# A change to a kernel

A Trainium2 kernel in raw Bass. Each change is traced through the code before it is run; then its result is given, and at the end why.

## The inputs

From the reference program:

~~~python
kernel_name = 'mk_early_fusion_d1_tok_img768_r4_2cabc1'
~~~

The reference program's inputs, by name, type and shape:

~~~text
x: float32 [8, 3, 96, 96]
txt: float32 [8, 512, 192]
L0_tok_W: float32 [192, 768]
L0_tok_b: float32 [192]
L0_attn_Wq: float32 [192, 192]
L0_attn_Wk: float32 [192, 192]
L0_attn_Wv: float32 [192, 192]
L0_attn_Wo: float32 [192, 192]
L0_attn_gammas: float32 [3]
L0_attn_gn_weight: float32 [192]
L0_attn_gn_bias: float32 [192]
L0_ffn_router_w: float32 [16, 192]
L0_ffn_w1: float32 [192, 3072]
L0_ffn_w2: float32 [3072, 192]
~~~

## The kernel

This version passes the check below. Parts that the changes do not touch are left out, as marked.

~~~python
from contextlib import ExitStack
import concourse.bass as bass
from concourse import mybir
F32 = mybir.dt.float32
F32R = mybir.dt.float32r
ALU = mybir.AluOpType
ACT = mybir.ActivationFunctionType
AX = mybir.AxisListType
P = 128
B = 8
D = 192
IMG = 36
TXT = 512
L = IMG + TXT
NT = -(-L // P)
LAST = L - (NT - 1) * P
HALF = L // 2
H = 3
HD = D // H
KT = 6
# ... lines 21 to 25 left out
WIDTH = [LX - I * P for I in range(NT)]
OFF = [sum(WIDTH[:I]) for I in range(NT)]
PW = sum(WIDTH)
E = 16
EW = [128] * 8 + [256] * 8
TILE_E = [e for e in range(E) for _ in range(EW[e] // P)]
NW = len(TILE_E)
LAST_OF = [max(k for k in range(NW) if TILE_E[k] == e) for e in range(E)]
TOPK = 8
W1_SHARE = NW * P // B
# ... lines 36 to 46 stand in the diff
    ctx = ExitStack()
    phase_a, staging = ExitStack(), ExitStack()
    def sb(name, shape, dt=F32, scope=ctx):
        return scope.enter_context(nc.sbuf_tensor(name, shape, dt))
    def sem(name):
        return ctx.enter_context(nc.semaphore(name))
    with ctx:
        h = sb("h", [P, B, NT, D])
        ident = sb("ident", [P, P])
        ct = sb("ct", [E, L])
        ps = ctx.enter_context(nc.psum_tensor("ps", [P, 8, 512], F32))
        psf = ps[:, :, :].rearrange("p b n -> p (b n)")
        def sg(name, shape, dt=F32):
            return sb(name, shape, dt, staging)
        aw_raw = sg("aw_raw", [P, 2, AW])
        pat, tokw = sg("pat", [P, KT, B * IMG]), sg("tokw", [P, KT, D])
# ... lines 63 to 67 left out
        w1_hi, w1_lo = sb("w1_hi", [P, 2, NW * P], F32R), sb("w1_lo", [P, 2, NW * P], F32R)
        w_raw = sb("w_raw", [P, W2_PART * 256])
        w1_raw = w_raw[:, 0:2 * W1_SHARE].rearrange("p (c n) -> p c n", c=2)
        w2_first = w_raw[:, :].rearrange("p (k n) -> p k n", k=W2_PART)
        def sa(name, shape, dt=F32):
            return sb(name, shape, dt, phase_a)
        decay = sa("decay", [P, H, L])
        xn = sa("xn", [P, NT, 256])
        xa_hi, xa_lo, xb = sa("xa_hi", [P, LX], F32R), sa("xa_lo", [P, LX], F32R), sa("xb", [P, LX], F32R)
        q01_hi, q01_lo = sa("q01_hi", [P, L], F32R), sa("q01_lo", [P, L], F32R)
        k01_hi, k01_lo = sa("k01_hi", [P, L], F32R), sa("k01_lo", [P, L], F32R)
        q2 = sa("q2", [P, L], F32R)
        k2_hi, k2_lo = sa("k2_hi", [P, L], F32R), sa("k2_lo", [P, L], F32R)
# ... lines 81 to 90 left out
        ot = sa("ot", [P, 2, L])
        y = sa("y", [P, 3, L], F32R)
        y01_hi, y01_lo, y2 = y[:, 0, :], y[:, 1, :], y[:, 2, :]
        x2 = sa("x2", [P, 3, L], F32R)
        lt = sa("lt", [E, NT * P])
# ... lines 96 to 106 left out
        gst, gmv, gtot = sa("gst", [P, 2, 12]), sa("gmv", [P, 2, 2]), sa("gtot", [P, 2, 2])
        gvar, grstd = sa("gvar", [P, 2]), sa("grstd", [P, 2])
        gscale, gshift, gtmp = sa("gscale", [P, 2]), sa("gshift", [P, 2]), sa("gtmp", [P, 2])
        gsub = sa("gsub", [P, 2])
        lmax, lsub, lexp = sa("lmax", [P, NT]), sa("lsub", [P, NT, E]), sa("lexp", [P, NT, E])
        top, left = sa("top", [P, NT, TOPK]), sa("left", [P, NT, E])
# ... lines 113 to 132 stand in the diff
        decay_built, decay_stored, ld_decay = sem("decay_built"), sem("decay_stored"), sem("ld_decay")
        aw_hi_ready, aw_lo_ready = sem("aw_hi_ready"), sem("aw_lo_ready")
        emb_done, emb_copied, embt_done, embt_copied = sem("emb_done"), sem("emb_copied"), sem("embt_done"), sem("embt_copied")
        ln1_var, ln1_rstd, ln1_normed, xn_ready = sem("ln1_var"), sem("ln1_rstd"), sem("ln1_normed"), sem("xn_ready")
        ln2_rstd, ln2_normed = sem("ln2_rstd"), sem("ln2_normed")
        xt_done, xt_ext, xt_hi, xt_lo = sem("xt_done"), sem("xt_ext"), sem("xt_hi"), sem("xt_lo")
        qk_done, qk_hi, qk_lo = sem("qk_done"), sem("qk_hi"), sem("qk_lo")
        v_done, v_copied = sem("v_done"), sem("v_copied")
        s_done, decayed, nm_ready = sem("s_done"), sem("decayed"), sem("nm_ready")
        exp_done, den_ready, probs_ready = sem("exp_done"), sem("den_ready"), sem("probs_ready")
        probs_scaled = sem("probs_scaled")
        pt_done, pt_copied = sem("pt_done"), sem("pt_copied")
        o_done, o_copied = sem("o_done"), sem("o_copied")
        gn_part, gn_sum, gn_var = sem("gn_part"), sem("gn_sum"), sem("gn_var")
        y_coeff, y_hi, y_lo = sem("y_coeff"), sem("y_hi"), sem("y_lo")
        wo_done, wo_added, ln2_var, xn2_ready = sem("wo_done"), sem("wo_added"), sem("ln2_var"), sem("xn2_ready")
        first_normed, last_normed = sem("first_normed"), sem("last_normed")
        x2t_done, x2_hi, x2_lo, x2_stored = sem("x2t_done"), sem("x2_hi"), sem("x2_lo"), sem("x2_stored")
        lg_done, lt_copied, lgn_done, l_sub, l_exp = sem("lg_done"), sem("lt_copied"), sem("lgn_done"), sem("l_sub"), sem("l_exp")
        comb_ready, ct_done, ct_copied, ct_stored = sem("comb_ready"), sem("ct_done"), sem("ct_copied"), sem("ct_stored")
        phase = sem("phase")
        tick = {n: sem(f"tick_{n}") for n in ("dve", "pool", "pe")}
        ld_w1, ld_w2, w1_split = sem("ld_w1"), sem("ld_w2"), sem("w1_split")
        w2_hi_ready, w2_lo_ready, w2_split = sem("w2_hi_ready"), sem("w2_lo_ready"), sem("w2_split")
        ld_x2, ld_gate = sem("ld_x2"), [sem(f"ld_gate{i}") for i in range(4)]
# ... lines 158 to 163 stand in the diff
        def iterations(eng, body):
            body(0, tail=False, router=False, more=True)
            body(1, tail=True, router=False, more=True)
            with eng.Fori(2, B - 1) as b:
                body(b, tail=True, router=True, more=True)
            body(B - 1, tail=True, router=True, more=False)
# ... lines 170 to 172 left out
        def tokens(ap, b, I):
            return ap[:rows(I), bass.ds(b, 1), I, :].rearrange("p a d -> p (a d)")
        @block.sync
        def _(sp):
            def load_h(b0, b1, s):
                src = txt[b0:b1]
                sp.dma_start(h[IMG:P, b0:b1, 0, :], src[:, 0:P - IMG, :].rearrange("b p d -> p b d")).then_inc(s, 16)
                for I in range(1, NT - 1):
                    lo = I * P - IMG
                    sp.dma_start(h[:, b0:b1, I, :], src[:, lo:lo + P, :].rearrange("b p d -> p b d")).then_inc(s, 16)
                sp.dma_start(h[0:LAST, b0:b1, NT - 1, :], src[:, TXT - LAST:TXT, :].rearrange("b p d -> p b d")).then_inc(s, 16)
            sp.dma_start(gam[:, :], gammas.partition_broadcast(P)).then_inc(ld_gam, 16)
            for i in range(2):
                part = slice(i * KT // 2, (i + 1) * KT // 2)
                sp.dma_start(pat[:, part, :], patches[:, part, :]).then_inc(ld_pat[i], 16)
                sp.dma_start(tokw[:, part, :], tok_w[:, part, :]).then_inc(ld_pat[i], 16)
# ... lines 189 to 194 left out
            sp.dma_start(gnb[:, :], gn_b).then_inc(ld_gn, 16)
            sp.wait_ge(decay_built, 1)
            sp.dma_start(decay_rows.rearrange("h (p l) -> p h l", l=DECAY_L), drow[:, :, :]).then_inc(decay_stored, 16)
            sp.wait_ge(decay_stored, 16)
            shifted = decay_rows[:, 127:127 + P * (DECAY_L - 1)].rearrange("h (p l) -> p h l", l=DECAY_L - 1)
# ... lines 200 to 215 stand in the diff
                    sp.dma_start(w1_raw, w1[:, :, bass.ds((b + 1) * W1_SHARE, W1_SHARE)]).then_inc(ld_w1, 16)
                else:
                    sp.dma_start(w2_first, w2[:, 0:W2_PART, :]).then_inc(ld_w2, 16)
# ... lines 219 to 224 stand in the diff
            sp.wait_ge(x2_stored, CREDIT + 16 * (B - 2))
            load_x2(0)
            sp.wait_ge(ld_w2, 16)
            sp.dma_start(w2_others[:, :, :], w2[:, W2_PART:NW, :]).then_inc(ld_w2, 16)
            load_x2(1)
# ... lines 230 to 267 stand in the diff
            pool.drain()
            pool.affine_select(out=ident[:, :], in_=ident[:, :], compare_op=ALU.not_equal, fill=1.0,
                               base=0, pattern=[[-1, P]], channel_multiplier=1).then_inc(consts, 1)
            pool.memset(zeros[:, :], 0.0)
            pool.memset(neg_half[:, :], -0.5).then_inc(consts, 1)
# ... lines 273 to 275 left out
            for t in (0, 1):
                for I in range(1, NT):
                    at = OFF[I] + WIDTH[I] - (NT - 1)
                    last = pool.memset(sc[t][:, at:at + I], 0.0)
# ... lines 280 to 285 left out
            pool.memset(head_mean[0:HD, 0:HD], 1.0 / HD)
            pool.memset(head_mean[HD:P, HD:P], 1.0 / HD)
            pool.drain()
            def rstd_of(b, var_sem, rs, m2, ve, nmean, ready):
# ... lines 290 to 293 left out
                pool.tensor_tensor(nmean[:, :], nmean[:, :], rs[:, :], ALU.mult).then_inc(ready, 1)
            def twice(normed, n, dst, ready):
                pool.wait_ge(normed, n)
                apart(pool, "pool")
                pool.tensor_copy(dst[:, :, D:256], dst[:, :, P:D]).then_inc(ready, 1)
            def halve_w1(b):
                pool.wait_ge(ld_w1, nth(b, 16, 16))
                apart(pool, "pool")
                if isinstance(b, int) and b == 0:
# ... lines 303 to 305 left out
                cols = bass.ds(b * W1_SHARE, W1_SHARE)
                for c in range(2):
                    pool.tensor_copy(w1_hi[:, c, cols], w1_raw[:, c, :])
                pool.drain()
                for c in range(2):
                    last = pool.tensor_tensor(w1_lo[:, c, cols], w1_raw[:, c, :], w1_hi[:, c, cols], ALU.subtract)
# ... lines 312 to 342 left out
            for q in range(1, NW // W2_PART):
                part = slice(q * W2_PART, (q + 1) * W2_PART)
                src = w2_others[:, (q - 1) * W2_PART:q * W2_PART, :]
# ... lines 346 to 352 left out
        def _(sc_eng):
            a = sc_eng
            def copy(dst, src):
                return a.activation(dst, src, ACT.Copy)
            a.wait_ge(ld_aw, 16)
            copy(aw_hi[:, :, :], aw_raw[:, :, :]).then_inc(aw_hi_ready, 1)
            a.wait_ge(emb_done, 1)
            a.activation(emb[:, 0, :], ps[:, 0, 0:B * IMG], ACT.Identity, bias=tokb[:, 0:1])
            a.activation(emb[0:HD, 1, :], ps[0:HD, 1, 0:B * IMG], ACT.Identity, bias=tokb[0:HD, 1:2]).then_inc(emb_copied, 1)
# ... lines 362 to 368 left out
            def x_hi(b, c):
                a.wait_ge(xt_ext, nth(b, 2, c + 1))
                copy((xa_hi, xb)[c][:, :], psf[:, 1024 * c:1024 * c + LX]).then_inc(xt_hi, 1)
# ... lines 372 to 381 left out
            def qk_round(b, tiles):
                for i, (dst, bank) in enumerate(((q01_hi, 6), (k01_hi, 4), (q2, 0), (k2_hi, 2))):
# ... lines 384 to 386 left out
                    copy(two(dst[:, :]), halves(bank)).then_inc(qk_hi, 1)
            def v_copy(b, parts):
                for i, (bank, t0, n) in enumerate(((5, 0, 2), (4, 2, 2), (3, 4, 1))):
# ... lines 390 to 393 left out
                    src = ps[:r, bank, 0:256 * n].rearrange("p (t d) -> p t d", t=n)
                    copy(v[:r, t0:t0 + n, 0:HD], src[:, :, 0:HD])
                    copy(v[:r, t0:t0 + n, P + HD:3 * P], src[:, :, HD:256]).then_inc(v_copied, 1)
# ... lines 397 to 425 left out
            def o_copy(b, i):
# ... lines 427 to 431 left out
                copy(ot[:, i, 512:L], ps[:, 7, tail:tail + LAST]).then_inc(o_copied, 1)
# ... lines 433 to 440 left out
            def x2_round(t, bank, dst):
                a.wait_ge(x2t_done, nth(t, 3, 1))
                if dst is x2:
                    a.wait_ge(x2_stored, CREDIT + 16 * t)
                copy(dst[:, 0, 512:L], ps[:, bank, X2_AT:X2_AT + LAST])
                copy(dst[:, 2, 512:L], ps[:, bank, X2_AT + 64:X2_AT + 64 + LAST]).then_inc(x2_hi, 1)
                a.wait_ge(x2t_done, nth(t, 3, 2))
                copy(dst[:, 0, 0:512], ps[:, 6, :]).then_inc(x2_hi, 1)
                a.wait_ge(x2t_done, nth(t, 3, 3))
                copy(dst[:, 2, 0:512], ps[:, 7, :]).then_inc(x2_hi, 1)
            def logits_copy(t, bank):
                a.wait_ge(lg_done, nth(t, 1, 1))
                copy(lt[:, 0:L].rearrange("p (a n) -> p a n", a=2), ps[0:E, bank:bank + 2, 0:HALF]).then_inc(lt_copied, 1)
# ... lines 454 to 456 left out
            def comb_copy(t, bank):
                a.wait_ge(ct_done, nth(t, 1, 1))
                a.wait_ge(ct_stored, CREDIT + 16 * t)
                copy(ct[:, 0:512], ps[0:E, bank, :])
                copy(ct[:, 512:L], ps[0:E, bank + 1, 0:LAST]).then_inc(ct_copied, 1)
            def body(b, tail, router, more):
# ... lines 463 to 504 left out
                if not more:
                    exps(b, 2, (1, 2, 3, 4))
                if more:
                    x_hi(b + 1, 0)
                if router:
                    comb_copy(u, 4 if more else 0)
                if more:
                    x_hi(b + 1, 1)
                    exps(b, 2, (1, 2, 3, 4))
            def drain(t, u):
                scale_probs(t)
                pt_copy(t, 2)
                o_copy(t, 1)
                for i in range(2):
                    y_round(t, i)
                    y_whole(t, i)
                norm_apply(u, rstdb, nmrb, ln2_rstd, xn2, ln2_normed)
                x2_round(u, 4, x2)
                norm_apply(t, rstdb, nmrb, ln2_rstd, xn2, last_normed, range(DVE_TILES, NT))
                logits_copy(u, 0)
                x2_round(t, 4, y)
                logits_exp(u)
                logits_copy(t, 6)
                logits_exp(t)
                comb_copy(u, 4)
                a.activation(zero_score[0][:, :], nm[0][:, :], ACT.Gelu_apprx_tanh)
                comb_copy(t, 6)
            for s in (x2_stored, ct_stored, ct_copied):
                a.sem_inc(s, CREDIT)
            norm_apply(0, rstd, nmr, ln1_rstd, xn, first_normed, range(DVE_TILES, NT))
            x_hi(0, 0)
            x_hi(0, 1)
            iterations(a, body)
            drain(B - 1, B - 2)
            end_of_phase_a(a)
# ... lines 540 to 581 stand in the diff
            dve.drain()
            dve.memset(drow[:, :, 127:128], 1.0)
            dve.wait_ge(ld_gam, 16)
            for hh in range(H):
                dve.tensor_copy(drow[:, hh, 128:129], gam[:, hh:hh + 1])
            n = 1
            while n < L - 1:
                m = min(n, L - 1 - n)
                dve.drain()
                for hh in range(H):
                    last = dve.tensor_scalar(drow[:, hh, 128 + n:128 + n + m], drow[:, hh, 128:128 + m],
                                             drow[:, hh, 127 + n:128 + n], None, ALU.mult)
# ... lines 594 to 603 left out
            def norm_parts(b, s6, tiles=range(NT)):
                for I in tiles:
                    dve.bn_stats(s6[:rows(I), I, :], tokens(h, b, I))
            def norm_join(s6, m2, ve, signal):
                for I in range(NT):
                    dve.bn_aggr(m2[:rows(I), I, :], s6[:rows(I), I, :])
                dve.drain()
                dve.tensor_scalar(ve[:, :], m2[:, :, 1], EPS, None, ALU.add).then_inc(signal, 1)
            def norm_share(b, rs, nmean, rs_ready, dst, normed):
                dve.wait_ge(rs_ready, nth(b, 1, 1))
                for I in range(NT):
                    r = rows(I)
                    for at, f0 in ((0, 0), (D, P)):
                        if at or I < DVE_TILES:
                            last = dve.tensor_scalar(dst[:r, I, at:at + D - f0], tokens(h, b, I)[:, f0:D],
                                                     rs[:r, I:I + 1], nmean[:r, I:I + 1], ALU.mult, ALU.add)
                last.then_inc(normed, 1)
            def image_tokens(i):
                return dve.tensor_copy(h[0:IMG, 2 * i:2 * i + 2, 0, :],
                                       ps[0:IMG, 2 + i, 0:2 * D].rearrange("p (b d) -> p b d", b=2))
# ... lines 624 to 641 left out
            def sub(dst, src, hi):
                return dve.tensor_tensor(dst, src, hi, ALU.subtract)
# ... lines 644 to 647 left out
            def x_ext(b):
                for i, bank in enumerate((0, 2)):
                    dve.wait_ge(xt_done, nth(b, 2, i + 1))
                    dve.memset(ps[:, bank + 1, LAST:SUMS], 0.0)
                    dve.tensor_reduce(ps[:, bank + 1, SUMS:KEY_LAST],
                                      ps[:, bank, :].rearrange("p (t n) -> p t n", n=P), AX.X, ALU.add).then_inc(xt_ext, 1)
            def x_lo(b, chunks=(0, 1)):
                for c in chunks:
                    dve.wait_ge(xt_hi, nth(b, 2, c + 1))
                    if c == 0:
                        sub(xa_lo[:, :], psf[:, 0:LX], xa_hi[:, :]).then_inc(xt_lo, 1)
                    else:
                        sub(xb[HD:P, :], psf[HD:P, 1024:1024 + LX], xb[HD:P, :]).then_inc(xt_lo, 1)
            def qk_rest(b, tiles):
                for i, (dst, hi, bank) in enumerate(((q01_lo, q01_hi, 6), (k01_lo, k01_hi, 4), (q2, q2, 0), (k2_lo, k2_hi, 2))):
# ... lines 663 to 666 left out
                    sub(two(dst[p0:P, :]), halves(bank, p0), two(hi[p0:P, :])).then_inc(qk_lo, 1)
            def apply_decay(b, hh):
                s = hh % 2
                for I in range(NT):
# ... lines 671 to 675 left out
                    if I == 0:
                        dst, tab, src = two(dst), two(tab), ps[:, 0:2, 0:HALF]
                    elif I == 1:
                        src = ps[:, 2, 0:n]
                    else:
                        src = ps[:r, 3, S_AT[I]:S_AT[I] + n]
# ... lines 682 to 684 left out
                    if I in (0, NT - 1):
                        dve.drain()
                        cols = slice(0, 1) if I == 0 else slice(1, NT)
                        dve.tensor_scalar(nm[s][:, cols], mx[s][:, cols], -1.0, None, ALU.mult).then_inc(nm_ready, 1)
# ... lines 689 to 703 left out
            def gn_partial(t):
# ... lines 705 to 714 left out
                dve.tensor_tensor(gmv[:, :, 1], gmv[:, :, 1], gtmp[:, :], ALU.add).then_inc(gn_part, 1)
            def gn_variance(t):
# ... lines 717 to 723 left out
                dve.tensor_scalar(gvar[:, :], gvar[:, :], 0.0, EPS, ALU.max, ALU.add).then_inc(gn_var, 1)
            def y_rest(t):
                for i, (p0, lo, hi) in enumerate(((0, y01_lo, y01_hi), (HD, y2, y2))):
                    dve.wait_ge(y_hi, nth(t, 2, i + 1))
                    sub(lo[p0:P, :], ot[p0:P, i, :], hi[p0:P, :]).then_inc(y_lo, 1)
            def add_attention(t, banks, parts=(0, 1, 2)):
                for i in parts:
                    bank, t0, n = banks[i], 2 * i, (2, 2, 1)[i]
# ... lines 732 to 734 left out
                    src = ps[:r, bank, 0:256 * n].rearrange("p (t d) -> p t d", t=n)[:, :, 0:D]
                    dve.tensor_tensor(dst, src, dst, ALU.add).then_inc(wo_added, 1)
# ... lines 737 to 750 left out
            def router_shift(t):
# ... lines 752 to 755 left out
                dve.tensor_tensor(lsub[:, :, :], logits, wide(lmax[:, :], E), ALU.subtract).then_inc(l_sub, 1)
            def router_choose(t):
# ... lines 758 to 771 left out
                dve.tensor_tensor(comb[:, :, :], chosen[:, :, :], wide(tinv[:, :], E), ALU.mult).then_inc(comb_ready, 1)
            def body(b, tail, router, more):
# ... lines 774 to 808 left out
                if more:
# ... lines 810 to 817 left out
                if not more:
                    add_attention(t, (6, 7, 3))
            def drain(t, u):
                gn_partial(t)
                gn_variance(t)
                norm_stats(u, st6b, mvb, vepsb, ln2_var)
                y_rest(t)
                for i, tiles in enumerate(((0, 1), (2, 3), (4,))):
                    add_attention(t, (0, 1, 3), (i,))
                    norm_parts(t, st6b, tiles)
                dve.drain()
                dve.wait_ge(ln2_rstd, nth(u, 1, 1))
                norm_join(st6b, mvb, vepsb, ln2_var)
                x2_rest(u, 4, x2)
                norm_share(t, rstdb, nmrb, ln2_rstd, xn2, last_normed)
                x2_rest(t, 4, y)
                router_shift(u)
                router_choose(u)
                router_shift(t)
                dve.wait_ge(ct_done, nth(u, 1, 1))
                router_choose(t)
            x_ext(0)
            x_lo(0)
            iterations(dve, body)
            drain(B - 1, B - 2)
            end_of_phase_a(dve)
            def w2_rest(i, k0, k1):
# ... lines 845 to 900 stand in the diff
                return pe.matmul(dst, w, x, start=start, stop=stop)
            def series(dst, pairs):
                for i, (w, x) in enumerate(pairs):
                    last = mm(dst, w, x, i == 0, i == len(pairs) - 1)
                return last
            for k in range(KT):
# ... lines 907 to 910 left out
                for bank, f0, f1 in ((0, 0, P), (1, P, D)):
                    last = mm(ps[0:f1 - f0, bank, 0:B * IMG], tokw[:, k, f0:f1], pat[:, k, :], k == 0, k == KT - 1)
# ... lines 913 to 915 left out
            for b in range(B):
                at = (b % 2) * D
                pe.transpose(ps[0:IMG, 2 + b // 2, at:at + P], emb[:, 0, b * IMG:(b + 1) * IMG], ident[:, :])
                last = pe.transpose(ps[0:IMG, 2 + b // 2, at + P:at + D], emb[0:HD, 1, b * IMG:(b + 1) * IMG], ident[0:HD, 0:HD])
# ... lines 920 to 923 left out
            def x_transpose(b):
                if isinstance(b, int) and b == 0:
# ... lines 926 to 929 left out
                for c in range(2):
                    for I in range(NT):
                        r = rows(I)
                        bank, at = (2 * c, I * P) if I < NT - 1 else (2 * c + 1, 0)
                        last = pe.transpose(ps[:, bank, at:at + r], xn[:r, I, c * P:(c + 1) * P], ident[:r, :r])
                    last.then_inc(xt_done, 1)
            def qk(b, tail, router):
                for tile, bank in ((0, 6), (1, 4), (2, 0), (3, 2)):
                    if tile == 0 and tail:
                        pe.wait_ge(o_copied, nth(b - 1, 2, 1))
                        if router:
                            pe.wait_ge(wo_added, nth(b - 2, 3, 1))
                    if tile == 1 and router:
                        pe.wait_ge(wo_added, nth(b - 2, 3, 3))
# ... lines 944 to 951 left out
            def values(b, tail):
                ah, al, bh, bl = weights(QK_W, QK_W + V_W)
                for I in range(NT):
# ... lines 955 to 963 left out
                    bank, at = (5 - I // 2, (I % 2) * 256) if I < NT - 1 else (3, 0)
# ... lines 965 to 968 left out
            def scores(b, hh, tail, router):
# ... lines 970 to 975 left out
                for I in range(NT):
# ... lines 977 to 989 left out
                    if I == 0:
                        parts = [(ps[:, 0, 0:HALF], 0, HALF), (ps[:, 1, 0:HALF], HALF, L)]
                    elif I == 1:
                        parts = [(ps[:, 2, 0:n], P, L)]
                    else:
                        parts = [(ps[:r, 3, S_AT[I]:S_AT[I] + n], I * P, L)]
# ... lines 996 to 999 left out
            def gn_sums(t, head):
# ... lines 1001 to 1003 left out
                mm(ps[:, 2, GN_AT:GN_AT + 4], head_mean[:, :], gmv[:, :, :].rearrange("p i k -> p (i k)"), True, True).then_inc(gn_sum, 1)
            def project(t, others_free, banks):
                ah, al, bh, bl = weights(QK_W + V_W, QK_W + V_W + O_W)
                pe.wait_ge(y_lo, nth(t, 2, 1))
                for I in range(NT):
# ... lines 1009 to 1012 left out
                    bank, at = banks[I // 2], (I % 2) * 256
# ... lines 1014 to 1020 left out
            def probs_transpose(b, hh, groups=(0, 1, 2, 3)):
                s = hh % 2
                def tile(dst, I, J):
                    n = P if J < NT - 1 else KEY_LAST
                    r, at = rows(I), OFF[I] + (J - I) * P
# ... lines 1026 to 1047 left out
            def attend(b, hh):
                first, last_head = hh != 1, hh != 0
# ... lines 1050 to 1080 left out
            def logits_transpose(u, head):
# ... lines 1082 to 1085 left out
                for I in range(NT):
                    at = LG_AT + I * E
                    last = pe.transpose(ps[:, 2, at:at + E], lt[:, I * P:(I + 1) * P], ident[0:E, 0:E])
                last.then_inc(lgn_done, 1)
            def comb_transpose(u, first):
                pe.wait_ge(comb_ready, nth(u, 1, 1))
                for I in range(NT):
                    bank, at = (first, I * P) if I < NT - 1 else (first + 1, 0)
                    last = pe.transpose(ps[0:E, bank, at:at + P], comb[:, I, :], ident[:, :])
                last.then_inc(ct_done, 1)
            def body(b, tail, router, more):
# ... lines 1097 to 1133 left out
                if more:
                    x_transpose(b + 1)
                if not more:
                    pe.wait_ge(decayed, nth(b, NT * H, NT * H))
                if router:
                    comb_transpose(u, 4 if more else 0)
# ... lines 1140 to 1159 stand in the diff
                probs_transpose(t, 2)
                pe.wait_ge(wo_added, nth(u, 3, 3))
                attend(t, 2)
                gn_sums(t, False)
                pe.wait_ge(ct_copied, CREDIT + nth(u - 1, 1, 1))
                project(t, None, (0, 1, 3))
                pe.wait_ge(o_copied, nth(t, 2, 2))
                x2_transpose(u, 4, (xn2_ready, nth(u, 1, 1)))
                pe.wait_ge(wo_added, nth(t, 3, 3))
                logits(u, x2, (0, 1))
                x2_transpose(t, 4, (last_normed, 2))
                pe.wait_ge(gn_var, nth(t, 1, 1))
                logits_transpose(u, False)
                logits(t, y, (6, 7))
                pe.wait_ge(l_sub, nth(u, 1, 1))
# ... lines 1175 to 1233 stand in the diff
X2_AT = 320
S_AT = {2: 0, 3: L - 2 * P, 4: (L - 2 * P) + (L - 3 * P)}
def _stack(np, wt):
    return np.ascontiguousarray(np.stack([wt[0:128], np.concatenate([wt[128:192], wt[128:192]])], axis=1))
def kernel(x, txt, L0_tok_W, L0_tok_b, L0_attn_Wq, L0_attn_Wk, L0_attn_Wv, L0_attn_Wo, L0_attn_gammas,
           L0_attn_gn_weight, L0_attn_gn_bias, L0_ffn_router_w, L0_ffn_w1, L0_ffn_w2):
# ... lines 1240 to 1247 left out
    w2 = f(L0_ffn_w2).reshape(NW, P, D).transpose(1, 0, 2)
    def columns(vec):
        return np.stack([vec[0:128], np.concatenate([vec[128:192], vec[128:192]])], axis=1)
    arrays = {
        "patches": img.transpose(1, 0, 2),
        "txt": f(txt),
        "tok_w": f(L0_tok_W).T.reshape(KT, P, D).transpose(1, 0, 2),
# ... lines 1255 to 1264 left out
    args = [nc.dram_tensor(n, a.shape, F32, kind="ExternalInput").ap() for n, a in arrays.items()]
    out = nc.dram_tensor("out", (B, L, D), F32, kind="ExternalOutput").ap()
# ... lines 1267 to 1269 left out
~~~

## The check

Each version is built for the chip and then run in the instruction-level simulator with its race detector on. The run must end, and the outputs must be finite and agree with the reference within bounds. A version can fail by a data race, a semaphore race, a deadlock, NaN or inf, wrong values, a read of memory that it has not written, or a refusal by the build. The simulator fills memory that was never written with NaN and refuses most reads of bytes that still belong to an earlier tile.

## Change 1, to the kernel above

~~~diff
--- before.py
+++ after.py
@@ -36,11 +36,18 @@
 W2_PART = NW // 4
 W2_HEAD = 1
 CREDIT = 1
+TOKENS = B * L
+TW = 488
+NTT = -(-TOKENS // TW)
+SEG = 4
+X2_EARLY = 5
 QK_W, V_W, O_W, R_W = 512, 256, D, E
 AW = QK_W + V_W + O_W + R_W
 DECAY_L = 127 + L + 1
 def rows(I):
     return P if I < NT - 1 else LAST
+def width(t):
+    return min(TW, TOKENS - t * TW)
 def nth(b, per, k):
     return b * per + k
 def early_fusion(nc, patches, txt, tok_w, tok_b, gammas, gn_w, gn_b, attn_w, w1, w2, out):
@@ -113,20 +120,23 @@
         chosen, tsum, tinv, comb = sa("chosen", [P, NT, E]), sa("tsum", [P, NT]), sa("tinv", [P, NT]), sa("comb", [P, NT, E])
         phase_a.close()
         w2_staging = ExitStack()
-        sb("x2_first", [P, B - 3, 3, L], F32, w2_staging)
+        sb("x2_first", [P, X2_EARLY, 3, TW], F32, w2_staging)
         w2_others = sb("w2_others", [P, NW - W2_PART, 256], F32, w2_staging)
         w2_staging.close()
-        x2_all = sb("x2_all", [P, B, 3, L], F32R)
-        gate = [sb(f"gate{i}", [P, 2, HALF]) for i in range(4)]
-        act = [sb(f"act{i}", [P, 2, HALF]) for i in range(3)]
-        act_hi = [sb(f"act_hi{i}", [P, 2, HALF], F32R) for i in range(3)]
-        act_lo = [sb(f"act_lo{i}", [P, 2, HALF], F32R) for i in range(3)]
+        x2_all = sb("x2_all", [P, NTT, 3, TW], F32R)
+        gate = [sb(f"gate{i}", [P, TW]) for i in range(4)]
+        act = [sb(f"act{i}", [P, TW]) for i in range(3)]
+        act_hi = [sb(f"act_hi{i}", [P, TW], F32R) for i in range(3)]
+        act_lo = [sb(f"act_lo{i}", [P, TW], F32R) for i in range(3)]
         w2_hi, w2_lo = sb("w2_hi", [P, NW, P], F32R), sb("w2_lo", [P, NW, P], F32R)
         w2_r = sb("w2_r", [P, NW, P], F32R)
-        out_a, out_r, out_t = sb("out_a", [P, L]), sb("out_r", [P, L]), sb("out_t", [P, NT, HD])
+        out_a, out_r, out_t = sb("out_a", [P, TW]), sb("out_r", [P, TW]), sb("out_t", [P, SEG, HD])
+        res = [h[:, i, 0:SEG, :] for i in range(2)]
         decay_rows = nc.dram_tensor("decay_rows", [H, P * DECAY_L], F32).ap()
-        x2_dram = nc.dram_tensor("x2_dram", [B, P, 3 * L], F32).ap()
-        comb_dram = nc.dram_tensor("comb_dram", [B, E, L], F32).ap()
+        x2_dram = nc.dram_tensor("x2_dram", [P, 3, TOKENS], F32).ap()
+        comb_dram = nc.dram_tensor("comb_dram", [E, TOKENS], F32).ap()
+        h_dram = nc.dram_tensor("h_dram", [TOKENS, D], F32).ap()
+        out_rows = out.rearrange("b l d -> (b l) d")
         ld_aw, ld_pat, ld_gam, ld_gn = sem("ld_aw"), [sem("ld_pat0"), sem("ld_pat1")], sem("ld_gam"), sem("ld_gn")
         ld_h0, ld_h = sem("ld_h0"), sem("ld_h")
         consts = sem("consts")
@@ -158,6 +168,7 @@
         up_done, gelu_done, gated, act_hi_ready, act_lo_ready = sem("up_done"), sem("gelu_done"), sem("gated"), sem("act_hi_ready"), sem("act_lo_ready")
         down_done, acc_a_copied, acc_r_copied = sem("down_done"), sem("acc_a_copied"), sem("acc_r_copied")
         outt_done, out_ready, out_stored = sem("outt_done"), sem("out_ready"), sem("out_stored")
+        h_stored, ld_res = sem("h_stored"), sem("ld_res")
         block = ctx.enter_context(nc.Block())
         def apart(eng, name):
             eng.sem_inc(tick[name], 1)
@@ -200,16 +211,21 @@
             sp.dma_start(decay[:, :, :], shifted[:, :, 0:L]).then_inc(ld_decay, 16)
             def store_x2(u, src):
                 sp.wait_ge(x2_lo, nth(u, 3, 3))
-                sp.dma_start(x2_dram[bass.ds(u, 1), :, :].rearrange("a p n -> p (a n)"),
-                             src[:, :, :].rearrange("p c n -> p (c n)").bitcast(F32)).then_inc(x2_stored, 16)
+                sp.dma_start(x2_dram[:, :, bass.ds(u * L, L)], src[:, :, :].bitcast(F32)).then_inc(x2_stored, 16)
             def store_ct(u):
                 sp.wait_ge(ct_copied, CREDIT + nth(u, 1, 1))
-                sp.dma_start(comb_dram[bass.ds(u, 1), :, :].rearrange("a e n -> e (a n)"),
-                             ct[:, :]).then_inc(ct_stored, 16)
-            def load_x2(b):
-                if b:
-                    sp.wait_ge(ld_x2, 16 * b)
-                sp.dma_start(x2_all[:, b, :, :].bitcast(F32), x2_dram[b].rearrange("p (c n) -> p c n", c=3)).then_inc(ld_x2, 16)
+                sp.dma_start(comb_dram[:, bass.ds(u * L, L)], ct[:, :]).then_inc(ct_stored, 16)
+            def store_h(u):
+                sp.wait_ge(wo_added, nth(u, 3, 3))
+                dst = h_dram[bass.ds(u * L, L), :]
+                src = h[:, bass.ds(u, 1), :, :].rearrange("p a t d -> p (a t) d")
+                sp.dma_start(dst[0:(NT - 1) * P, :].rearrange("(t p) d -> p t d", p=P), src[:, 0:NT - 1, :]).then_inc(h_stored, 16)
+                sp.dma_start(dst[(NT - 1) * P:L, :], src[0:LAST, NT - 1, :]).then_inc(h_stored, 16)
+            def load_x2(t):
+                if t:
+                    sp.wait_ge(ld_x2, 16 * t)
+                n = width(t)
+                sp.dma_start(x2_all[:, t, :, 0:n].bitcast(F32), x2_dram[:, :, t * TW:t * TW + n]).then_inc(ld_x2, 16)
             def body(b, tail, router, more):
                 sp.wait_ge(w1_split, nth(b, 1, 1))
                 if more:
@@ -219,6 +235,7 @@
                 if router:
                     store_x2(b - 2, x2)
                     store_ct(b - 2)
+                    store_h(b - 2)
             iterations(sp, body)
             sp.wait_ge(exp_done, nth(B - 1, H, H))
             sp.wait_ge(o_done, nth(B - 1, 2, 1))
@@ -230,38 +247,51 @@
             sp.wait_ge(o_done, nth(B - 1, 2, 2))
             sp.wait_ge(ct_stored, CREDIT + 16 * (B - 2))
             for e in range(4):
-                sp.dma_start(gate[e][:, :, :].rearrange("p a n -> p (a n)"),
-                             comb_dram[0, e, :].partition_broadcast(P)).then_inc(ld_gate[e], 16)
-            for b in range(2, B - 3):
-                load_x2(b)
+                sp.dma_start(gate[e][:, :], comb_dram[e, 0:TW].partition_broadcast(P)).then_inc(ld_gate[e], 16)
+            for t in range(2, X2_EARLY):
+                load_x2(t)
             store_x2(B - 2, x2)
             store_ct(B - 2)
+            store_h(B - 2)
             store_x2(B - 1, y)
+            store_h(B - 1)
             sp.wait_ge(x2_stored, CREDIT + 16 * B)
             end_of_phase_a(sp)
-            def gates(b, first, end=E):
+            def gates(t, first, end):
+                n = width(t)
                 for e in range(first, end):
                     last = LAST_OF[(e - 4) % E] + 1
-                    sp.wait_ge(gated, nth(b, NW, last) if e >= 4 else nth(b - 1, NW, last))
-                    src = comb_dram[bass.ds(b, 1), e, :].rearrange("a n -> (a n)").partition_broadcast(P)
-                    sp.dma_start(gate[e % 4][:, :, :].rearrange("p a n -> p (a n)"), src).then_inc(ld_gate[e % 4], 16)
-            def store_out(b):
-                sp.wait_ge(out_ready, nth(b, 2, 2))
-                dst = out[bass.ds(b, 1), :, :].rearrange("a n d -> (a n) d")
-                src = h[:, bass.ds(b, 1), :, :].rearrange("p a t d -> p (a t) d")
-                sp.dma_start(dst[0:(NT - 1) * P, :].rearrange("(t p) d -> p t d", p=P), src[:, 0:NT - 1, :]).then_inc(out_stored, 16)
-                sp.dma_start(dst[(NT - 1) * P:L, :], src[0:LAST, NT - 1, :]).then_inc(out_stored, 16)
+                    sp.wait_ge(gated, nth(t, NW, last) if e >= 4 else nth(t - 1, NW, last))
+                    src = comb_dram[e, t * TW:t * TW + n].partition_broadcast(P)
+                    sp.dma_start(gate[e % 4][:, 0:n], src).then_inc(ld_gate[e % 4], 16)
+            def by_segment(ap, t):
+                return ap[t * TW:t * TW + width(t), :].rearrange("(g p) d -> p g d", g=SEG)
+            def load_res(t):
+                if t >= 2:
+                    sp.wait_ge(out_stored, 16 * (t - 1))
+                r = width(t) // SEG
+                sp.dma_start(res[t % 2][:r, :, :], by_segment(h_dram, t)).then_inc(ld_res, 16)
+            def store_out(t):
+                sp.wait_ge(out_ready, t + 1)
+                r = width(t) // SEG
+                sp.dma_start(by_segment(out_rows, t), res[t % 2][:r, :, :]).then_inc(out_stored, 16)
             store_ct(B - 1)
-            gates(0, 4)
+            gates(0, 4, E // 2)
             sp.wait_ge(ct_stored, CREDIT + 16 * B)
             sp.wait_ge(w2_split, NW // W2_PART - 1)
-            for b in range(B - 3, B):
-                load_x2(b)
-            with sp.Fori(1, B) as b:
-                gates(b, 0)
-                store_out(b - 1)
-            store_out(B - 1)
-            sp.wait_ge(out_stored, 32 * B)
+            for t in range(X2_EARLY, NTT):
+                load_x2(t)
+            sp.wait_ge(h_stored, 32 * B)
+            load_res(0)
+            gates(0, E // 2, E)
+            for t in range(1, NTT):
+                gates(t, 0, E // 2)
+                store_out(t - 1)
+                gates(t, E // 2, E)
+                sp.wait_ge(ld_res, 16 * t)
+                load_res(t)
+            store_out(NTT - 1)
+            sp.wait_ge(out_stored, 16 * NTT)
         @block.gpsimd
         def _(pool):
             pool.memset(ident[:, :], 0.0)
@@ -540,42 +570,38 @@
             def round_w2(k0, k1):
                 copy(w2_hi[:, k0:k1, :], w2_first[:, k0:k1, 0:P])
                 copy(w2_r[:, k0:k1, :], w2_first[:, k0:k1, P:256]).then_inc(w2_hi_ready, 1)
-            def gelu(b, k):
-                a.wait_ge(up_done, nth(b, NW, k + 1))
-                if k >= 3 or not isinstance(b, int) or b:
-                    a.wait_ge(act_lo_ready, nth(b, NW, k - 2))
-                a.activation(act[k % 3][:, :, :], ps[:, 2 * (k % 2):2 * (k % 2) + 2, 0:HALF],
-                             ACT.Gelu_apprx_tanh).then_inc(gelu_done, 1)
-            def act_round(b, k):
-                a.wait_ge(gated, nth(b, NW, k + 1))
-                if k >= 3 or not isinstance(b, int) or b:
-                    a.wait_ge(down_done, nth(b, NW, k - 2))
-                copy(act_hi[k % 3][:, :, :], act[k % 3][:, :, :]).then_inc(act_hi_ready, 1)
-            def ffn(b, more):
-                gelu(b, 2)
-                for k in range(2, NW - 1):
-                    gelu(b, k + 1)
-                    act_round(b, k)
-                if more:
-                    gelu(b + 1, 0)
-                act_round(b, NW - 1)
-                if more:
-                    act_round(b + 1, 0)
-                    gelu(b + 1, 1)
-                a.wait_ge(down_done, nth(b, NW, NW))
-                copy(out_a[:, :].rearrange("p (a n) -> p a n", a=2), ps[:, 4:6, 0:HALF]).then_inc(acc_a_copied, 1)
-                if more:
-                    act_round(b + 1, 1)
-            gelu(0, 0)
-            gelu(0, 1)
+            def gelu(j):
+                n = width(j // NW)
+                a.wait_ge(up_done, j + 1)
+                if j >= 3:
+                    a.wait_ge(act_lo_ready, j - 2)
+                a.activation(act[j % 3][:, 0:n], ps[:, j % 4, 0:n], ACT.Gelu_apprx_tanh).then_inc(gelu_done, 1)
+            def act_round(j):
+                n = width(j // NW)
+                a.wait_ge(gated, j + 1)
+                if j >= 3:
+                    a.wait_ge(down_done, j - 2)
+                copy(act_hi[j % 3][:, 0:n], act[j % 3][:, 0:n]).then_inc(act_hi_ready, 1)
+            def acc_copy(t):
+                n = width(t)
+                a.wait_ge(down_done, nth(t, NW, NW))
+                if t:
+                    a.wait_ge(outt_done, t)
+                copy(out_a[:, 0:n], ps[:, 4 + 2 * (t % 2), 0:n]).then_inc(acc_a_copied, 1)
+            gelu(0)
+            gelu(1)
             round_w2(0, W2_HEAD)
-            act_round(0, 0)
-            act_round(0, 1)
+            act_round(0)
+            act_round(1)
             round_w2(W2_HEAD, W2_PART)
-            ffn(0, True)
-            with a.Fori(1, B - 1) as b:
-                ffn(b, True)
-            ffn(B - 1, False)
+            gelu(2)
+            for j in range(2, NTT * NW):
+                if j + 1 < NTT * NW:
+                    gelu(j + 1)
+                act_round(j)
+                if j % NW == 0:
+                    acc_copy(j // NW - 1)
+            acc_copy(NTT - 1)
         @block.vector
         def _(dve):
             dve.memset(drow[:, :, :], 0.0)
@@ -845,56 +871,50 @@
                 dve.wait_ge(w2_hi_ready, i + 1)
                 sub(w2_lo[:, k0:k1, :], w2_first[:, k0:k1, 0:P], w2_hi[:, k0:k1, :])
                 sub(w2_r[:, k0:k1, HD:P], w2_first[:, k0:k1, P + HD:256], w2_r[:, k0:k1, HD:P]).then_inc(w2_lo_ready, 1)
-            def weigh(b, k):
-                e = TILE_E[k]
-                dve.wait_ge(gelu_done, nth(b, NW, k + 1))
-                dve.wait_ge(ld_gate[e % 4], 16 * (b * (E // 4) + e // 4 + 1))
-                dve.tensor_tensor(act[k % 3][:, :, :], act[k % 3][:, :, :], gate[e % 4][:, :, :],
-                                  ALU.mult).then_inc(gated, 1)
-            def act_rest(b, k):
-                dve.wait_ge(act_hi_ready, nth(b, NW, k + 1))
-                sub(act_lo[k % 3][:, :, :], act[k % 3][:, :, :], act_hi[k % 3][:, :, :]).then_inc(act_lo_ready, 1)
-            def ffn(b, more):
-                weigh(b, 2)
-                for k in range(2, NW - 1):
-                    weigh(b, k + 1)
-                    act_rest(b, k)
-                if more:
-                    weigh(b + 1, 0)
-                act_rest(b, NW - 1)
-                if more:
-                    act_rest(b + 1, 0)
-                dve.wait_ge(down_done, nth(b, NW, NW))
-                dve.tensor_copy(out_r[:, :].rearrange("p (a n) -> p a n", a=2), ps[:, 6:8, 0:HALF]).then_inc(acc_r_copied, 1)
-                if more:
-                    weigh(b + 1, 1)
-                dve.wait_ge(outt_done, nth(b, 1, 1))
-                groups = []
-                for r, t0, n, bank in ((P, 0, NT - 1, 4), (LAST, NT - 1, 1, 5)):
-                    hb = h[:r, bass.ds(b, 1), t0:t0 + n, :].rearrange("p a t d -> p (a t) d")
-                    main = ps[:r, bank, 0:P * n].rearrange("p (t d) -> p t d", t=n)
-                    rest = ps[:r, bank + 2, 0:P * n].rearrange("p (t d) -> p t d", t=n)
-                    groups.append((hb, rest, out_t[:r, t0:t0 + n, :]))
-                    last = dve.tensor_tensor(hb[:, :, 0:P], main, hb[:, :, 0:P], ALU.add)
-                last.then_inc(out_ready, 1)
-                for hb, rest, part in groups:
-                    dve.tensor_tensor(part, rest[:, :, HD:P], hb[:, :, P:D], ALU.add)
-                dve.drain()
-                for hb, rest, part in groups:
-                    last = dve.tensor_tensor(hb[:, :, P:D], rest[:, :, 0:HD], part, ALU.add)
-                last.then_inc(out_ready, 1)
-                if more:
-                    act_rest(b + 1, 1)
-            weigh(0, 0)
-            weigh(0, 1)
+            def weigh(j):
+                t, e = j // NW, TILE_E[j % NW]
+                n = width(t)
+                dve.wait_ge(gelu_done, j + 1)
+                dve.wait_ge(ld_gate[e % 4], 16 * (t * (E // 4) + e // 4 + 1))
+                dve.tensor_tensor(act[j % 3][:, 0:n], act[j % 3][:, 0:n], gate[e % 4][:, 0:n], ALU.mult).then_inc(gated, 1)
+            def act_rest(j):
+                n = width(j // NW)
+                dve.wait_ge(act_hi_ready, j + 1)
+                sub(act_lo[j % 3][:, 0:n], act[j % 3][:, 0:n], act_hi[j % 3][:, 0:n]).then_inc(act_lo_ready, 1)
+            def acc_copy(t):
+                n = width(t)
+                dve.wait_ge(down_done, nth(t, NW, NW))
+                if t:
+                    dve.wait_ge(outt_done, t)
+                dve.tensor_copy(out_r[:, 0:n], ps[:, 5 + 2 * (t % 2), 0:n]).then_inc(acc_r_copied, 1)
+            def add_out(t):
+                r, bank = width(t) // SEG, 4 + 2 * (t % 2)
+                hb = res[t % 2]
+                main = ps[:r, bank, :].rearrange("p (g d) -> p g d", g=SEG)
+                rest = ps[:r, bank + 1, :].rearrange("p (g d) -> p g d", g=SEG)
+                dve.wait_ge(outt_done, t + 1)
+                dve.wait_ge(ld_res, 16 * (t + 1))
+                dve.tensor_tensor(out_t[:r, :, :], rest[:, :, HD:P], hb[:r, :, P:D], ALU.add)
+                dve.tensor_tensor(hb[:r, :, 0:P], main, hb[:r, :, 0:P], ALU.add)
+                dve.drain()
+                dve.tensor_tensor(hb[:r, :, P:D], rest[:, :, 0:HD], out_t[:r, :, :], ALU.add).then_inc(out_ready, 1)
+            weigh(0)
+            weigh(1)
             w2_rest(0, 0, W2_HEAD)
-            act_rest(0, 0)
-            act_rest(0, 1)
+            act_rest(0)
+            act_rest(1)
             w2_rest(1, W2_HEAD, W2_PART)
-            ffn(0, True)
-            with dve.Fori(1, B - 1) as b:
-                ffn(b, True)
-            ffn(B - 1, False)
+            weigh(2)
+            for j in range(2, NTT * NW):
+                if j + 1 < NTT * NW:
+                    weigh(j + 1)
+                act_rest(j)
+                if j % NW == 0:
+                    acc_copy(j // NW - 1)
+                if j % NW == 3 and j > NW:
+                    add_out(j // NW - 1)
+            acc_copy(NTT - 1)
+            add_out(NTT - 1)
         @block.tensor
         def _(pe):
             def mm(dst, w, x, start, stop):
@@ -1140,20 +1160,18 @@
                 if tail and more:
                     pe.wait_ge(o_copied, nth(b, 2, 1))
                     project(t, (ct_copied, CREDIT + nth(u, 1, 1)) if router else None, (6, 4, 5))
-            def up(b, k, parts=(0, 1)):
-                if k == 0 and 0 in parts:
-                    pe.wait_ge(ld_x2, 16 * (b + 1))
-                if k >= 2 or not isinstance(b, int) or b:
-                    pe.wait_ge(gelu_done, nth(b, NW, k - 1))
+            def up(j):
+                t, k = divmod(j, NW)
+                n = width(t)
+                if k == 0:
+                    pe.wait_ge(ld_x2, 16 * (t + 1))
+                if j >= 4:
+                    pe.wait_ge(gelu_done, j - 3)
                 w = slice(k * P, (k + 1) * P)
-                for n in parts:
-                    def x(c):
-                        return x2_all[:, bass.ds(b, 1), c, n * HALF:(n + 1) * HALF].rearrange("p a n -> p (a n)")
-                    last = series(ps[:, 2 * (k % 2) + n, 0:HALF],
-                                  [(w1_hi[:, 0, w], x(0)), (w1_lo[:, 0, w], x(0)), (w1_hi[:, 0, w], x(1)),
-                                   (w1_hi[:, 1, w], x(2)), (w1_lo[:, 1, w], x(2))])
-                if 1 in parts:
-                    last.then_inc(up_done, 1)
+                x = [x2_all[:, t, c, 0:n] for c in range(3)]
+                series(ps[:, j % 4, 0:n],
+                       [(w1_hi[:, 0, w], x[0]), (w1_lo[:, 0, w], x[0]), (w1_hi[:, 0, w], x[1]),
+                        (w1_hi[:, 1, w], x[2]), (w1_lo[:, 1, w], x[2])]).then_inc(up_done, 1)
             def drain(t, u):
                 pe.wait_ge(o_copied, nth(t, 2, 1))
                 project(u, None, (6, 7, 3))
@@ -1175,59 +1193,45 @@
                 logits_transpose(t, False)
                 comb_transpose(u, 4)
                 pe.wait_ge(w1_split, B)
-                up(0, 0)
+                up(0)
                 comb_transpose(t, 6)
-                up(0, 1)
+                up(1)
             x_transpose(0)
             iterations(pe, body)
             drain(B - 1, B - 2)
             end_of_phase_a(pe)
-            def down(b, k):
-                pe.wait_ge(act_lo_ready, nth(b, NW, k + 1))
-                if isinstance(b, int) and b == 0 and k in (0, W2_HEAD):
+            def down(j):
+                t, k = divmod(j, NW)
+                n, bank = width(t), 4 + 2 * (t % 2)
+                pe.wait_ge(act_lo_ready, j + 1)
+                if t == 0 and k in (0, W2_HEAD):
                     pe.wait_ge(w2_lo_ready, 2 if k else 1)
-                elif isinstance(b, int) and b == 0 and k % W2_PART == 0:
+                elif t == 0 and k % W2_PART == 0:
                     pe.wait_ge(w2_split, k // W2_PART)
+                if t >= 2 and k == 0:
+                    pe.wait_ge(out_ready, t - 1)
                 first, last_k = k == 0, k == NW - 1
-                hi, lo = act_hi[k % 3], act_lo[k % 3]
-                if k == 0 and (not isinstance(b, int) or b):
-                    pe.wait_ge(out_ready, nth(b - 1, 2, 1))
-                for n in range(2):
-                    mm(ps[:, 4 + n, 0:HALF], w2_hi[:, k, :], hi[:, n, :], first, False)
-                    mm(ps[:, 4 + n, 0:HALF], w2_lo[:, k, :], hi[:, n, :], False, False)
-                    mm(ps[:, 4 + n, 0:HALF], w2_hi[:, k, :], lo[:, n, :], False, last_k)
-                if k == 0 and (not isinstance(b, int) or b):
-                    pe.wait_ge(out_ready, nth(b - 1, 2, 2))
-                for n in range(2):
-                    mm(ps[:, 6 + n, 0:HALF], w2_r[:, k, :], hi[:, n, :], first, False)
-                    last = mm(ps[:, 6 + n, 0:HALF], w2_r[:, k, :], lo[:, n, :], False, last_k)
-                last.then_inc(down_done, 1)
-            def ffn(b, more):
-                for k in range(NW):
-                    if 2 <= k < NW - 2:
-                        up(b, k + 2)
-                    elif k >= NW - 2 and more:
-                        up(b + 1, k + 2 - NW)
-                    down(b, k)
-                if more:
-                    up(b + 1, 2, (0,))
-                pe.wait_ge(acc_a_copied, nth(b, 1, 1))
-                pe.wait_ge(acc_r_copied, nth(b, 1, 1))
-                for I in range(NT):
-                    r = rows(I)
-                    bank, at = (4, I * P) if I < NT - 1 else (5, 0)
-                    pe.transpose(ps[:r, bank, at:at + P], out_a[:, I * P:I * P + r], ident[:, :])
-                    last = pe.transpose(ps[:r, bank + 2, at:at + P], out_r[:, I * P:I * P + r], ident[:, :])
+                hi, lo = act_hi[j % 3][:, 0:n], act_lo[j % 3][:, 0:n]
+                mm(ps[:, bank, 0:n], w2_hi[:, k, :], hi, first, False)
+                mm(ps[:, bank, 0:n], w2_lo[:, k, :], hi, False, False)
+                mm(ps[:, bank, 0:n], w2_hi[:, k, :], lo, False, last_k)
+                mm(ps[:, bank + 1, 0:n], w2_r[:, k, :], hi, first, False)
+                mm(ps[:, bank + 1, 0:n], w2_r[:, k, :], lo, False, last_k).then_inc(down_done, 1)
+            def out_transpose(t):
+                r, bank = width(t) // SEG, 4 + 2 * (t % 2)
+                pe.wait_ge(acc_a_copied, t + 1)
+                pe.wait_ge(acc_r_copied, t + 1)
+                for g in range(SEG):
+                    pe.transpose(ps[:r, bank, g * P:(g + 1) * P], out_a[:, g * r:(g + 1) * r], ident[:, :])
+                    last = pe.transpose(ps[:r, bank + 1, g * P:(g + 1) * P], out_r[:, g * r:(g + 1) * r], ident[:, :])
                 last.then_inc(outt_done, 1)
-                if more:
-                    up(b + 1, 2, (1,))
-                    up(b + 1, 3)
-            up(0, 2)
-            up(0, 3)
-            ffn(0, True)
-            with pe.Fori(1, B - 1) as b:
-                ffn(b, True)
-            ffn(B - 1, False)
+            for j in range(NTT * NW):
+                if j + 2 < NTT * NW:
+                    up(j + 2)
+                down(j)
+                if j % NW == 1 and j > NW:
+                    out_transpose(j // NW - 1)
+            out_transpose(NTT - 1)
 DVE_TILES = 2
 LG_AT = L - P
 GN_AT = LG_AT + NT * E
~~~

### Trace

1. The diff, hunk by hunk.
   - Constants: TOKENS = 8·548 = 4384, TW = 488, NTT = 9 (last width 480), SEG = 4 (122 or 120 rows), X2_EARLY = 5.
   - Buffers: x2_first, x2_all, gate, act, act_hi/lo, out_a/r/t resized; `res` aliases h[:, 0..1, 0:4, :]. x2_dram and comb_dram now have one TOKENS axis, the innermost; h_dram and out_rows are new.
   - Semaphores: h_stored, ld_res.
   - SP: store_h, new load_x2, gates, load_res, store_out and an unrolled loop over t.
   - ACT/DVE/PE: flat index j over 216 steps; up uses bank j%4, down uses banks 4,5 (even t) or 6,7 (odd t).

2. Space and overlay. x2_first is 5·3·488·4 = 29280 B; w2_others adds 18432 and ends at 47712. x2_all is 9·1464·4 = 52704 B, against 52608 before. Each gate is 1952 B against 2192, so the gates run 52704..60512 inside the old 52608..61376. Tile 5 starts at 5·5856 = 29280, exactly at w2_others, and its load follows `sp.wait_ge(w2_split, NW // W2_PART - 1)`. w2_others now starts 3600 B earlier, over older q/k space perhaps. Its load follows `sp.wait_ge(exp_done, nth(B - 1, H, H))`, after all scores, so q and k are dead.

3. Are early x2 tiles stored before they are read? Tiles 0..4 cover tokens 0..2439. The wait is CREDIT + 96: batches 0..5, tokens below 3288, the only six stores issued by then. Tiles 5..8 follow `x2_stored, CREDIT + 16 * B`. Early gates read tokens 0..487, batch 0, after ct_stored 97. Closed.

4. h_dram and res. store_h(u) waits wo_added 3(u+1), so h[u] is final. Sixteen DMAs of 16 give h_stored 256, and `sp.wait_ge(h_stored, 32 * B)` is the full total, so it needs every one. Only then does load_res(0) overwrite h[:, 0]. The engines' own phase A reads of h end before end_of_phase_a, whose body is not printed; its name and use on every engine's stream suggest a barrier.

5. up and PSUM. up(j) for j ≥ 4 waits gelu_done j-3, so gelu(j-4) has left bank j%4. up(0), up(1) in drain take banks 0 and 1, a subset of the old 0..3. comb_transpose(t, 6) uses 6,7. No clash.

6. down and out. For j = 24..47 down writes 6,7 while out_transpose(0), after down(25), writes 4,5 once both copies are done. down(48) waits out_ready 1, so add_out(0) has read banks 4,5. down(72) waits 2. ACT reads bank 4 and DVE bank 5 in acc_copy, different banks. A transpose takes out_a[:, g·122:(g+1)·122] into 122 rows and 128 columns; 4·128 = 512 fills one bank. The row order g·122+p matches `"(g p) d -> p g d"`. Values agree.

7. out_a reuse: acc_copy(t) waits outt_done t, so transposes of t-1 are complete. act slots: gelu(j) waits act_lo_ready j-2, so act_rest(j-3) is done; act_round(j) waits down_done j-2. The three-slot ring holds. In add_out, `dve.drain()` stands before the last add, whose increment covers all three writes.

8. Does SP deadlock? t = 1: gates e = 0..7 need gated at most 24+4 = 28, which is weigh(27), issued at j = 26. store_out(0) needs add_out(0) at DVE j = 27, which follows weigh(28) on expert 4, already loaded. Expert 8 is needed at j = 32. load_res(1) follows gates up to e = 15, which need gated for k ≤ 15, and is used at j = 51. Final: load_res(8) at t = 8 feeds add_out(8). No cycle. For t = 0 the wait on w2_split 3 stands before expert 8; Pool's waits there are partly left out, and nothing printed ties that split to experts 8 and up.

9. ld_gate: one semaphore per slot, each reload after gated of the slot's previous user, hence after the previous load landed. ld_res: `sp.wait_ge(ld_res, 16 * t)` precedes load_res(t), so one load at most is in flight. Both are serial.

10. out_stored, however, has intermediate waits: `if t >= 2: sp.wait_ge(out_stored, 16 * (t - 1))`. Which stores are issued when it runs? In trip t the order is gates(t, 0, 8), `store_out(t - 1)`, gates(t, 8, 16), ld_res wait, load_res(t).
   - Trip 1: store_out(0) is issued, +16. load_res(1) has no out_stored wait.
   - Trip 2: store_out(1) is issued, +16. load_res(2) waits out_stored ≥ 16, with two stores' increments outstanding.
   - Trip 3: stores 0, 1, 2 issued; wait ≥ 32.
   - Trip 8: stores 0..7 issued; wait ≥ 112 out of 128.

11. Does anything prove that store 0's increments have landed before store 1 is issued? store_out(1) waits out_ready 2. add_out(1) waits outt_done 2 and ld_res 32. ld_res 32 comes from load_res(1), which waits h_stored, gates, out_ready 1 and ld_res 16. down(48) waits out_ready, which precedes store 0. No path passes through a wait for store 0's own increments. Being on the same SP queue does not help: the Trainium skill's page "DMA: Bandwidth & Descriptors" says completion is not FIFO per issuing engine, and that two DMAs in flight on one semaphore let a wait pass early because the later one's increments fill the count. So ≥ 16 can be met by store 1's increments, or by a mix.

12. The consequence in memory: load_res(2) writes res[0] = h[:, 0, 0:4, :], which store_out(0) reads. The wait meant as its guard is this one. In practice store 0 was issued a whole tile (24 steps) earlier, so values would come out right; the fault is of order. The rest of the kernel keeps to one DMA per counted wait: `sp.wait_ge(ld_w2, 16)`, `sp.wait_ge(ld_x2, 16 * t)`, ld_res. out_stored had only a final total before; that total, 144 = 9·16, is still sound.

13. Weighing. Space, PSUM banks, token mapping and slot rings hold on the printed lines. The fault is the intermediate out_stored wait with two stores outstanding, first met at t = 2. It is ambiguous on every schedule as far as ordering goes. The forecast is a semaphore race reported on out_stored.

Verdict before the run: it fails with a semaphore race (chance of passing: 14 in 100).

### Result

The version failed with a semaphore race.

~~~text
SemaphoreRace: SP (I-286) waits for semaphore $193 out_stored >= 16, which can be met by SP (I-231) (incremented it to 16) and also by SP (I-267) (incremented it to 32): on hardware the wait may pass after either.
~~~

## Trying a fix

Steps 10 and 11 already found this. The message's I-286 is the wait in `load_res(2)` for `out_stored` >= 16; I-231 and I-267 are the DMAs of `store_out(0)` and `store_out(1)`. A repair must order each store's increments after the previous store's; a wait in `store_out` does that.

~~~diff
--- before.py
+++ after.py
@@ -274,4 +274,6 @@
             def store_out(t):
                 sp.wait_ge(out_ready, t + 1)
+                if t:
+                    sp.wait_ge(out_stored, 16 * t)
                 r = width(t) // SEG
                 sp.dma_start(by_segment(out_rows, t), res[t % 2][:r, :, :]).then_inc(out_stored, 16)
~~~

With the new wait, store t is issued only after the 16·t increments of stores 0 to t-1, so the wait in `load_res(t)` for 16·(t-1) has only increments of store t-1 beyond it, ordered after those it counts. The last total stays 144. No deadlock arises, since an issued store needs nothing further from SP. No semaphore or space is added. The remaining risk is a second fault hidden in left-out lines or in the new overlay. Chance of passing: 84 in 100.

The patched version passed the check.

The run confirms that the new wait in `store_out` closes the race on `out_stored` in the simulator; the patched version was not run on a chip. The text before the patch says "A repair must order each store's increments after the previous store's". That is not the only way: one semaphore per slot of `res` would also do. The patch cures the race but adds more order than needed, and gives up the overlap of neighbouring stores. With it, the `out_stored` wait in `load_res` is already met.

## Why change 1 failed

A wait on a partial count proves that one particular DMA is complete only if the increments that it does not count are ordered after it or after those that it counts. The message and the Trainium skill's DMA page rest on this. The count awaited therefore does not by itself show that the rows have been stored. Within one ring a later write does come after an earlier read; the fault reported is in the count on `out_stored`. Before the change, `out_stored` had only the final wait `sp.wait_ge(out_stored, 32 * B)`, the full total, and no load reused the rows being stored.

The trace in hindsight. The forecast of the trace was right, and steps 10 and 11 decided it. One side remark in step 12 is too wide: the kernel does not keep to one DMA per counted wait everywhere, since `sp.wait_ge(h_stored, 32 * B)` covers sixteen DMAs, as step 4 counts; that wait is sound because it asks for the full total. The total of 144 in step 12 is the new one; the old one was 32·8 = 256. Step 4 took a barrier from the name of `end_of_phase_a`, whose body is left out; step 2 guessed "over older q/k space perhaps"; step 8 left Pool's waits open. The pass of the patched version, in the simulator, turned up nothing in those three places. No second fault was named.

To carry over. When a change adds a wait on a partial count of a DMA semaphore to guard a reused buffer, count the increments on that semaphore from every DMA that is not ordered after the wait; if they exceed the count awaited and the surplus ones are not ordered after the counted ones, give each slot its own semaphore or wait for each DMA before issuing the next.
